# A change to a kernel

A Trainium2 kernel in raw Bass. Each change is traced through the code before it is run; then its result is given, and at the end why.

## The kernel

This version passes the check below. Parts that the changes do not touch are left out, as marked.

~~~python
import concourse.bass as bass
from concourse import mybir
from contextlib import ExitStack
import math
import numpy as np
BATCH, TOKENS, DIM = 8, 512, 128
P = 128
TILES = TOKENS // P
A_HEADS = 16
A_HDIM = DIM // A_HEADS
DEPTH, HEADS, HDIM, WINDOW = 6, 16, 64, 32
INNER = HEADS * HDIM
FF = int(DIM * 4 * 2 / 3)
PAIRS = HEADS // 2
KEYS = 2 * WINDOW
# ... lines 16 to 22 left out
def constants():
    f = np.float32
    out = {"ident": np.eye(P, dtype=f)}
# ... lines 26 to 32 left out
    for g in range(4):
        for hh in range(4):
            for d in range(A_HDIM):
                src, dst = A_HDIM * (4 * g + hh) + d, 32 * hh + d
# ... lines 37 to 55 left out
    b = np.arange(KEYS)[None, :]
# ... lines 57 to 59 left out
    out["masks"] = m.astype(mybir.dt.np(mybir.dt.bfloat16))
    return out
LAST_STEP = NT + 6
def ring_order():
    out = []
    for g in range(-1, LAST_STEP + 1):
        mine = [("V0", g - 1), ("V1", g - 1), ("O0", g - 2), ("O1", g - 2), ("T0", g), ("T1", g), ("T2", g), ("T3", g),
                ("P0", g - 1), ("P1", g - 1)]
        out += [(name, k) for name, k in mine if 0 <= k < NT]
    return out
RING = {fill: i for i, fill in enumerate(ring_order())}
def program(nc, t_in, out):
    f32, f32r, bf16 = mybir.dt.float32, mybir.dt.float32r, mybir.dt.bfloat16
    ALU, ACT, AX = mybir.AluOpType, mybir.ActivationFunctionType, mybir.AxisListType
    def need(eng, sem, value):
        if not isinstance(value, int) or value > 0:
            eng.wait_ge(sem, value)
    ctx = ExitStack()
    with ctx:
        def alloc(stack):
            return (lambda n, s, d=f32: stack.enter_context(nc.sbuf_tensor(n, s, d)),
                    lambda n, s, d=f32: stack.enter_context(nc.psum_tensor(n, s, d)),
                    lambda n: stack.enter_context(nc.semaphore(n)))
        sb, _, _ = alloc(ctx)
        resT = sb("resT", [P, BATCH, TOKENS])
# ... lines 85 to 97 stand in the diff
RSQRT_PARTS = 2
RSQRT_STEPS = 1 + 4 + 3
def rsqrt(nc, dve, x, y, t, sem, base):
    first_guess(nc, x, y, sem)
    cubic(nc, dve, x, y, t, sem, base)
    newton(nc, dve, x, y, t, sem, base)
    dve.wait_ge(sem, base + RSQRT_STEPS)
def first_guess(nc, x, y, sem):
    i32, ALU = mybir.dt.int32, mybir.AluOpType
    nc.vector.tensor_scalar(y.bitcast(i32), x.bitcast(i32), -0.5, float(0x5F3759DF), ALU.mult, ALU.add).then_inc(sem, 1)
def cubic(nc, dve, x, y, t, sem, base):
    ALU = mybir.AluOpType
    dve.wait_ge(sem, base + 1)
    nc.vector.tensor_tensor(t, y, y, ALU.mult).then_inc(sem, 1)
    dve.wait_ge(sem, base + 2)
    nc.vector.scalar_tensor_tensor(t, t, CUBIC, x, ALU.mult, ALU.mult).then_inc(sem, 1)
    dve.wait_ge(sem, base + 3)
    nc.vector.scalar_tensor_tensor(t, t, -1.25 / CUBIC, t, ALU.add, ALU.mult).then_inc(sem, 1)
    dve.wait_ge(sem, base + 4)
    nc.vector.scalar_tensor_tensor(y, t, 1.875, y, ALU.add, ALU.mult).then_inc(sem, 1)
def newton(nc, dve, x, y, t, sem, base):
    ALU = mybir.AluOpType
    dve.wait_ge(sem, base + 5)
    nc.vector.tensor_tensor(t, y, y, ALU.mult).then_inc(sem, 1)
    dve.wait_ge(sem, base + 6)
# ... lines 123 to 145 stand in the diff
        mine = [("h", batch_at(s, H_AT)), ("q", batch_at(s, Q_AT)), ("qr", batch_at(s, QR_AT)),
                ("k", batch_at(s, K_AT)), ("kr", batch_at(s, KR_AT)), ("v", batch_at(s, V_AT)),
                ("stackq", group_at(s, STACKQ_AT)), ("stackk", group_at(s, STACKK_AT)),
                ("stack2", group_at(s, STACK2_AT)), ("turn", group_at(s, TURN_AT)), ("back", group_at(s, BACK_AT)),
                ("y", batch_at(s, Y_AT)), ("yt", batch_at(s, YT_AT)), ("h2", batch_at(s, H2_AT))]
        out += [(name, k) for name, k in mine if k is not None]
    return out
BY_VECTOR = ("q", "qr", "k", "kr", "turn", "back", "yt")
GEN = {fill: i for i, fill in enumerate(gen_order())}
GEN_ACT = {fill: i for i, fill in enumerate(f for f in gen_order() if f[0] not in BY_VECTOR)}
GEN_DVE = {fill: i for i, fill in enumerate(f for f in gen_order() if f[0] in BY_VECTOR)}
GEN_LIST = gen_order()
# ... lines 158 to 168 stand in the diff
    with ctx:
        sb, ps, sem = alloc(ctx)
        xtok = sb("xtok", [P, BATCH * TILES, DIM])
        w_raw = sb("w_raw", [P, 4, P])
        wT = sb("wT", [P, 6, P])
        wmod = sb("wmod", [P, 6, P])
        c_row = sb("c_row", [BATCH, P])
        cT = sb("cT", [P, BATCH])
        sgn = sb("sgn", [P, 2, BATCH])
        rope = sb("rope", [P, 4, TOKENS])
# ... lines 179 to 184 stand in the diff
        rstd = sb("rstd", [P, TILES])
        var = sb("var", [P, TILES])
        var_t = sb("var_t", [P, TILES])
        xn = sb("xn", [P, TILES, P])
        hT = sb("hT", [P, TOKENS])
        ahead_mod = sb("ahead_mod", [P, 2])
        after_mod = sb("after_mod", [P, 4])
        rot1 = sb("rot1", [P, 2, TOKENS])
        rot2 = sb("rot2", [P, 2, TOKENS])
        qk_hi = sb("qk_hi", [P, 2, 2, TOKENS], f32r)
        qk_lo = sb("qk_lo", [P, 2, 2, TOKENS], f32r)
        qG = sb("qG", [P, Q_HOMES, TOKENS], f32r)
        kG = sb("kG", [P, K_HOMES, 4, TOKENS], f32r)
        q2 = sb("q2", [P, 2, TOKENS], f32r)
        negmax = sb("negmax", [P, 2, TILES, P])
        wo_rows = sb("wo_rows", [P, 4, P])
        values = sb("values", [P, 2, TILES, A_HEADS, 32])
        probT = sb("probT", [P, 3, 4, TOKENS])
# ... lines 203 to 205 left out
        oN = sb("oN", [P, GROUPS, TOKENS])
        yT = sb("yT", [P, TOKENS])
        tm = [ps(f"tm{i}", [P, TOKENS]) for i in range(3)]
        km = [ps(f"km{i}", [P, TOKENS]) for i in range(2)]
# ... lines 210 to 214 left out
        mod_p = sem("mod_p"); mod_e = sem("mod_e"); mod_d = sem("mod_d"); sel_d = sem("sel_d")
        rot_w = sem("rot_w"); vec_e = sem("vec_e"); vec_z = sem("vec_z"); clear_d = sem("clear_d"); clear_k = sem("clear_k"); wo_p = sem("wo_p"); wo_d = sem("wo_d")
        st = sem("st"); passed = sem("passed"); rstd_d = sem("rstd_d"); nrm = sem("nrm"); ahead_d = sem("ahead_d"); after_d = sem("after_d")
        g_fill = sem("g_fill"); g_act = sem("g_act"); g_dve = sem("g_dve")
        rope_a = sem("rope_a"); hi_d = sem("hi_d"); lo_d = sem("lo_d")
        tm_full = sem("tm_full"); max_d = sem("max_d"); km_full = sem("km_full"); exp_d = sem("exp_d")
# ... lines 221 to 225 left out
        xv = t_in["L0_attn_x"].rearrange("b (t p) d -> p (b t) d", p=P)
        @block.sync
        def _(sp):
            sp.dma_start(c_row[:, :], t_in["L0_c"]).then_inc(loaded, 16)
            for i, w in enumerate(("Wq", "Wk", "Wv", "Wo")):
                sp.dma_start(w_raw[:, i, :], t_in["L0_attn_" + w]).then_inc(loaded, 16)
            sp.dma_start(ident[:, :], t_in["ident"]).then_inc(loaded, 16)
            sp.dma_start(masks[:, :], t_in["masks"]).then_inc(loaded, 16)
            sp.dma_start(wmod[:, :, :], t_in["L0_wmod"].rearrange("k (m f) -> k m f", m=6)).then_inc(loaded, 16)
            sp.dma_start(rows[:, 0:P], t_in["L0_ffn_ln_g"]).then_inc(loaded, 16)
            sp.dma_start(rows[:, P:2 * P], t_in["L0_ffn_ln_b"]).then_inc(loaded, 16)
            sp.dma_start(rows[:, 2 * P:3 * P], t_in["L0_ffn_b2"]).then_inc(loaded, 16)
            sp.dma_start(rows[:, 3 * P:], t_in["L0_ffn_b1"]).then_inc(loaded, 16)
            sp.dma_start(rope[:, :, :], t_in["a_rope"]).then_inc(loaded, 16)
            sp.dma_start(sel_raw[:, :, :], t_in["a_sel"].rearrange("p g s f -> p (g s) f")).then_inc(loaded, 16)
            sp.dma_start(one[:, :], t_in["a_one"]).then_inc(loaded, 16)
            sp.dma_start(xtok[:, :, :], xv).then_inc(x_in, 16)
            for b in range(BATCH):
                sp.wait_ge(g_dve, GEN_DVE["yt", b] + 1)
                tiles = slice(b * TILES, (b + 1) * TILES)
                sp.dma_start(x_attended[:, tiles, :], xtok[:, tiles, :]).then_inc(kept, 16)
# ... lines 247 to 251 left out
        def _(pe):
            pe.wait_ge(loaded, NLOAD)
            for i in range(4):
                nc.tensor.transpose(tm[0][:, i * P:(i + 1) * P], w_raw[:, i, :], ident[:, :])
            nc.tensor.transpose(tm[1][:, 0:BATCH], c_row[:, :], ident[0:BATCH, 0:BATCH]).then_inc(tr_w, 1)
            for i, (o, w) in enumerate(pieces):
                last = nc.tensor.transpose(tm[2][0:w, 8 * i:8 * i + DEPTH], rows[:, o:o + w],
                                           ident[0:DEPTH, 0:DEPTH])
            last.then_inc(tr_v, 1)
            pe.wait_ge(ev_w, 1)
            for g in range(4):
                last = nc.tensor.matmul(tm[0][:, g * P:(g + 1) * P], sel_raw[:, 5 * g + 4, :], wT[:, 3, :], start=True, stop=True)
            last.then_inc(wo_p, 1)
            pe.wait_ge(silu_d, 1)
            for m in range(6):
                last = nc.tensor.matmul(gen[0][:, m * BATCH:(m + 1) * BATCH], wmod[:, m, :], cT[:, :],
                                        start=True, stop=True)
# ... lines 269 to 275 stand in the diff
            def begin(name, k):
                i = GEN[name, k]
                if i >= 2:
                    user = GEN_LIST[i - 2]
                    if user[0] in BY_VECTOR:
                        pe.wait_ge(g_dve, GEN_DVE[user] + 1)
                    else:
                        pe.wait_ge(g_act, GEN_ACT[user] + 1)
                return gen[i % 2]
            def four_turns(bank, src):
                for j in range(TILES):
                    last = nc.tensor.transpose(bank[:, j * P:(j + 1) * P], src(j), ident[:, :])
                last.then_inc(g_fill, 1)
# ... lines 289 to 299 left out
            def stack(bank, gr, c, stop):
                b, g = divmod(gr, GROUPS)
                nc.tensor.matmul(bank[:, :], sel[:, 5 * g + 2 * c, :], qk_hi[:, b % 2, c, :], start=True, stop=False)
                return nc.tensor.matmul(bank[:, :], sel[:, 5 * g + 2 * c + 1, :], qk_lo[:, b % 2, c, :], start=False, stop=stop)
            def stack_rows(name, gr, c):
                bank = begin(name, gr)
                if c == 0:
                    pe.wait_ge(lo_d, 2 * (gr // GROUPS) + 1)
                else:
                    pe.wait_ge(lo_d, 2 * (gr // GROUPS) + 2)
                stack(bank, gr, c, True).then_inc(g_fill, 1)
            def stack_with_max(gr):
                bank = begin("stack2", gr)
                stack(bank, gr, 0, False)
                pe.wait_ge(max_d, PER * (gr + 1))
                for j in range(TILES):
                    last = nc.tensor.matmul(bank[:, j * P:(j + 1) * P], negmax[:, gr % 2, j, :], ident[:, :],
                                            start=False, stop=(j == TILES - 1))
# ... lines 318 to 345 stand in the diff
                    pe.wait_ge(g_act, GEN_ACT["v", b] + 1)
                pe.sem_inc(pe_passed, 1)
                width = TOKENS - k * P
                for hh in range(4):
                    last = nc.tensor.matmul(po[32 * hh:32 * hh + 32, k * P:TOKENS], values[:, b % 2, k, 4 * g + hh, :],
                                            probT[:, (4 * gr + k) % 3, hh, 0:width], start=(k == 0), stop=True,
                                            skip_group_check=True)
                last.then_inc(w_done, 1)
            for s in A_SLOTS:
                b = batch_at(s, H_AT)
                if b is not None:
                    bank = begin("h", b)
                    pe.wait_ge(nrm, TILES * (NORMS.index(("h", b)) + 1))
                    four_turns(bank, lambda j: xn[:, j, :])
                for name, off, w in (("q", Q_AT, 0), ("qr", QR_AT, 4), ("k", K_AT, 1), ("kr", KR_AT, 5)):
                    if batch_at(s, off) is not None:
                        project(name, batch_at(s, off), w)
                if batch_at(s, V_AT) is not None:
                    value_rows(batch_at(s, V_AT))
                if group_at(s, STACKQ_AT) is not None:
                    stack_rows("stackq", group_at(s, STACKQ_AT), 0)
                if group_at(s, STACKK_AT) is not None:
                    stack_rows("stackk", group_at(s, STACKK_AT), 1)
                if group_at(s, STACK2_AT) is not None:
                    stack_with_max(group_at(s, STACK2_AT))
                gr = group_at(s, TURN_AT)
# ... lines 372 to 375 left out
                gr = group_at(s, BACK_AT)
# ... lines 377 to 380 left out
                b = batch_at(s, Y_AT)
                if b is not None:
                    bank = begin("y", b)
                    pe.wait_ge(g_dve, GEN_DVE["back", GROUPS * b + GROUPS - 1] + 1)
                    for g in range(GROUPS):
                        last = nc.tensor.matmul(bank[:, :], wo_rows[:, g, :], oN[:, g, :], start=(g == 0), stop=(g == GROUPS - 1))
                    last.then_inc(g_fill, 1)
                b = batch_at(s, YT_AT)
                if b is not None:
                    bank = begin("yt", b)
                    pe.wait_ge(g_act, GEN_ACT["y", b] + 1)
                    four_turns(bank, lambda j: yT[:, j * P:(j + 1) * P])
                b = batch_at(s, H2_AT)
                if b is not None:
                    bank = begin("h2", b)
                    pe.wait_ge(nrm, TILES * (NORMS.index(("h2", b)) + 1))
                    four_turns(bank, lambda j: xn[:, j, :])
                if 0 <= s < NU:
# ... lines 399 to 407 stand in the diff
            nc.scalar.activation(wT[:, 0:4, :], tm[0][:, :].rearrange("p (i f) -> p i f", i=4), ACT.Copy).then_inc(ev_w, 1)
# ... lines 409 to 414 stand in the diff
            def filled(name, k):
                act.wait_ge(g_fill, GEN[name, k] + 1)
                return gbank(name, k)
            for s in A_SLOTS:
                b = batch_at(s, H_AT + 1)
                if b is not None:
                    bank = filled("h", b)
                    act.wait_ge(ahead_d, b + 1)
                    nc.scalar.activation(hT[:, :], bank[:, :], ACT.Identity, bias=ahead_mod[:, 0:1],
                                         scale=ahead_mod[:, 1:2]).then_inc(g_act, 1)
                b = batch_at(s, V_AT + 1)
                if b is not None:
                    bank = filled("v", b)
                    need(act, w_done, 16 * (b - 1))
                    nc.scalar.activation(values[:, b % 2, :, :, 0:A_HDIM], bank[:, :].rearrange(
                        "p (t h d) -> p t h d", t=TILES, h=A_HEADS), ACT.Copy).then_inc(g_act, 1)
                gr = group_at(s, STACKQ_AT + 1)
                if gr is not None:
                    bank = filled("stackq", gr)
                    nc.scalar.activation(qG[:, gr % Q_HOMES, :], bank[:, :], ACT.Copy).then_inc(g_act, 1)
                for hh in range(4):
                    gr = group_at(s, STACKK_AT + 1 + hh)
                    if gr is not None:
                        bank = filled("stackk", gr)
                        if gr < K_HOMES:
                            act.wait_ge(clear_k, gr + 1)
                        r = slice(32 * hh, 32 * hh + 32)
                        last = nc.scalar.activation(kG[r, gr % K_HOMES, hh, :], bank[r, :], ACT.Identity, bias=one[r, 0:1])
                        if hh == 3:
                            last.then_inc(g_act, 1)
                gr = group_at(s, STACK2_AT + 1)
                if gr is not None:
                    bank = filled("stack2", gr)
                    nc.scalar.activation(q2[:, gr % 2, :], bank[:, :], ACT.Copy).then_inc(g_act, 1)
                b = batch_at(s, Y_AT + 1)
                if b is not None:
                    bank = filled("y", b)
                    act.wait_ge(after_d, b + 1)
                    nc.scalar.activation(yT[:, :], bank[:, :], ACT.Copy, scale=after_mod[:, 0:1]).then_inc(g_act, 1)
                b = batch_at(s, H2_AT + 1)
                if b is not None:
                    bank = filled("h2", b)
                    nc.scalar.activation(resT[:, b, :], bank[:, :], ACT.Identity, bias=after_mod[:, 1:2],
                                         scale=after_mod[:, 2:3]).then_inc(g_act, 1)
                for c, off in ((0, Q_AT + 5), (1, K_AT + 5)):
                    b = batch_at(s, off)
                    if b is not None:
                        act.wait_ge(rope_a, 2 * b + c + 1)
# ... lines 463 to 469 stand in the diff
                        act.wait_ge(g_dve, GEN_DVE["back", gr - 2] + 1)
                    nc.scalar.activation(oT[:, gr % 2, :], po[:, :], ACT.Copy).then_inc(o_out, 1)
# ... lines 472 to 484 stand in the diff
            nc.gpsimd.memset(negmax[:, :, :, :], 0.0).then_inc(clear_d, 1)
            pool.wait_ge(clear_d, 2)
            nc.gpsimd.memset(values[:, :, :, :, A_HDIM:A_HDIM + 1], 1.0).then_inc(clear_d, 1)
            for s in A_SLOTS:
                for c, off in ((0, QR_AT + 2), (1, KR_AT + 2)):
                    b = batch_at(s, off)
                    if b is not None:
                        pool.wait_ge(g_dve, GEN_DVE[("qr", "kr")[c], b] + 1)
                        nc.gpsimd.tensor_tensor(rot1[:, c, :], rot1[:, c, :], rot2[:, c, :], ALU.add).then_inc(rope_a, 1)
                for c, off in ((0, Q_AT + 6), (1, K_AT + 6)):
                    b = batch_at(s, off)
                    if b is not None:
                        pool.wait_ge(hi_d, 2 * b + c + 1)
                        nc.gpsimd.tensor_tensor(qk_lo[:, b % 2, c, :], rot1[:, c, :], qk_hi[:, b % 2, c, :].bitcast(f32),
                                                ALU.subtract).then_inc(lo_d, 1)
                gr = group_at(s, TURN_AT + 2)
                if gr is not None:
# ... lines 502 to 504 left out
                    nc.gpsimd.tensor_copy(rden_w[:, gr % 2, :, :, :], rden[:, gr % 2, :, :].rearrange(
                        "p t (h o) -> p t h o", o=1).broadcast_to([P, TILES, 4, 32])).then_inc(wide_d, 1)
        @block.vector
        def _(dve):
            nc.vector.memset(vecs[:, :, :], 0.0).then_inc(vec_z, 1)
            for g in range(K_HOMES):
                nc.vector.memset(kG[:, g, :, :].bitcast(f32), 0.0).then_inc(clear_k, 1)
# ... lines 512 to 519 left out
            for i, (o, w) in enumerate(pieces):
                nc.vector.tensor_copy(vecs[0:w, i, :], tm[2][0:w, 8 * i:8 * i + DEPTH]).then_inc(vec_e, 1)
            dve.wait_ge(mod_p, 1)
            nc.vector.tensor_copy(mod[:, :, :], gen[0][:, 0:6 * BATCH].rearrange("p (m b) -> p m b", m=6)).then_inc(mod_e, 1)
            dve.wait_ge(mod_e, 1)
            both = mod[:, 1:5:3, :]
            gates = mod[:, 2:6:3, :]
# ... lines 527 to 537 left out
            def norm(name, b, part):
                i = NORMS.index((name, b))
                base, root = 9 * i, RSQRT_STEPS * i
                if part == 0:
                    for j in range(TILES):
                        nc.vector.bn_stats(stats[:, j:j + 1, :], xtok[:, b * TILES + j:b * TILES + j + 1, :]).then_inc(st, 1)
                if part == 1:
# ... lines 545 to 551 left out
                    dve.wait_ge(st, base + 9)
                    first_guess(nc, var[:, :], rstd[:, :], rstd_d)
                if part == 2:
                    cubic(nc, dve, var[:, :], rstd[:, :], var_t[:, :], rstd_d, root)
                if part == 3:
                    newton(nc, dve, var[:, :], rstd[:, :], var_t[:, :], rstd_d, root)
                if part == 4:
                    dve.wait_ge(rstd_d, root + RSQRT_STEPS)
                    if i:
                        dve.wait_ge(g_fill, GEN[NORMS[i - 1]] + 1)
                    for j in range(TILES):
                        nc.vector.tensor_scalar(xn[:, j:j + 1, :], xtok[:, b * TILES + j:b * TILES + j + 1, :], mv[:, j, 0:1],
                                                rstd[:, j:j + 1], ALU.subtract, ALU.mult).then_inc(nrm, 1)
            def filled(name, k):
# ... lines 566 to 579 stand in the diff
                    b = batch_at(s, off + 1)
                    if b is not None:
                        bank = filled(("q", "qr", "k", "kr")[2 * c + r], b)
                        need(dve, lo_d, 2 * (b - 1) + c + 1)
                        nc.vector.tensor_tensor((rot1, rot2)[r][:, c, :], bank[:, :], rope[:, 2 * c + r, :],
                                                ALU.mult).then_inc(g_dve, 1)
                gr = group_at(s, TURN_AT + 1)
                if gr is not None:
                    bank = filled("turn", gr)
                    need(dve, wide_d, gr - 1)
                    nc.vector.reciprocal(rden[:, gr % 2, :, :], bank[:, :].rearrange(
                        "p (t h d) -> p t h d", t=TILES, h=4)[:, :, :, A_HDIM]).then_inc(g_dve, 1)
                gr = group_at(s, BACK_AT + 1)
                if gr is not None:
                    bank = filled("back", gr)
                    if gr >= GROUPS:
                        dve.wait_ge(g_fill, GEN["y", gr // GROUPS - 1] + 1)
                    nc.vector.tensor_tensor(oN[:, gr % GROUPS, :], oT[:, gr % 2, :], bank[:, :], ALU.mult).then_inc(g_dve, 1)
                b = batch_at(s, Y_AT - 1)
                if b is not None:
                    if b:
                        dve.wait_ge(g_act, GEN_ACT["h2", b - 1] + 1)
                    nc.vector.tensor_copy(after_mod[:, :].rearrange("p (m o) -> p m o", o=1),
                                          mod[:, 2:6, b:b + 1]).then_inc(after_d, 1)
                b = batch_at(s, YT_AT + 1)
                if b is not None:
                    bank = filled("yt", b)
                    xb = xtok[:, b * TILES:(b + 1) * TILES, :]
                    nc.vector.tensor_tensor(xb, bank[:, :].rearrange("p (t f) -> p t f", t=TILES), xb, ALU.add).then_inc(g_dve, 1)
# ... lines 609 to 624 stand in the diff
    ALU, ACT, AX = mybir.AluOpType, mybir.ActivationFunctionType, mybir.AxisListType
    ctx = ExitStack()
    with ctx:
        sb, ps, sem = alloc(ctx)
        w_raw = sb("wqkv_raw", [P, WCHUNK])
        w_hi = sb("wqkv_hi", [P, 2, QKV], f32r)
        w_lo = sb("wqkv_lo", [P, 2, QKV], f32r)
        wo = sb("wo", [P, PAIRS, DIM])
        w1 = sb("w1", [P, 2 * FF])
        w2 = sb("w2", [P, 3, DIM])
        vec = sb("vec", [P, VECS])
        rope0 = sb("rope0", [P, 2, TILES, 2, HDIM])
        rope = sb("rope_b", [P, 2, TILES, 2, HDIM])
# ... lines 638 to 649 left out
        prob = [sb(f"prob_b{i}", [P, PAIRS, 2, KEYS]) for i in range(2)]
# ... lines 651 to 665 left out
        scr = ps("scr", [P, 2, PAIRS, KEYS])
# ... lines 667 to 685 left out
        wqkv = t_in["L0_ffn_Wqkv"]
# ... lines 687 to 694 left out
        def seq_at(g, lag):
            n, r = divmod(g - lag, TILES)
# ... lines 697 to 704 left out
        def _(sp):
            sp.dma_start(rope0[:, :, :, :, :], t_in["b_rope"]).then_inc(consts_in, 16)
            def load_qks(layer):
                for c, name in enumerate(("L0_ffn_q_scale", "L0_ffn_k_scale")):
                    sp.dma_start(qks[:, c, :], t_in[name][layer:layer + 1, :].broadcast_to([P, HDIM])).then_inc(qks_in, 16)
            def load_wo(layer):
                sp.dma_start(wo[:, :, :], t_in["L0_ffn_Wo"][layer, :, :].rearrange("(c p) f -> p c f", p=P)).then_inc(wo_in, 16)
            def load_w1(layer):
                sp.dma_start(w1[:, :], t_in["L0_ffn_W1"][layer, :, :]).then_inc(w1_in, 16)
            def load_w2(layer):
                w2v = t_in["L0_ffn_W2"]
                sp.dma_start(w2[:, 0:2, :], w2v[layer, 0:2 * P, :].rearrange("(c p) f -> p c f", p=P)).then_inc(w2_in, 16)
                sp.dma_start(w2[0:FF - 2 * P, 2, :], w2v[layer, 2 * P:FF, :]).then_inc(w2_in, 16)
            def load_chunk(i):
                layer, s = divmod(i, BATCH)
# ... lines 720 to 729 left out
            for k in range(NT):
                n, j = divmod(k, TILES)
# ... lines 732 to 757 left out
        def _(pe):
            pe.wait_ge(zeroed, 6)
            def begin(name, k):
                i = RING[name, k]
                need(pe, ring_free, i - 1)
# ... lines 763 to 771 left out
            def project(c, k):
                q, j = divmod(k, TILES)
# ... lines 774 to 786 left out
            def values(k, b):
                q, j = divmod(k, TILES)
# ... lines 789 to 793 left out
            def transpose_qk(k, i):
                half, c = divmod(i, 2)
# ... lines 796 to 798 left out
                for p in range(4):
                    o = (4 * half + p) * P
                    last = nc.tensor.transpose(bank[:, p * P:(p + 1) * P], rc[:, k % 2, c, o:o + P], ident[:, :])
                last.then_inc(ring_full, 1)
            def mask_scores(k):
                need(pe, sub_done, k)
                for s in range(2):
                    mask = win_mask[k % TILES].rearrange("p (o k) -> p o k", o=1).broadcast_to([P, PAIRS, KEYS])
                    nc.tensor.matmul(scr[:, s, :, :], ident_bf, mask, start=True, stop=True)
            def score(k, half):
# ... lines 809 to 811 left out
                for p in range(4 * half, 4 * half + 4):
                    for b in range(2):
                        for w in range(4):
                            s = b ^ (w // 2)
                            rows = slice(64 * b, 64 * b + 64)
                            last = nc.tensor.matmul(
                                scr[32 * w:32 * w + 32, s, p, :], qT[rows, p, 32 * w:32 * w + 32],
                                kT[rows, p, j * P + 32 * w:j * P + 32 * w + KEYS],
# ... lines 820 to 822 left out
            def transpose_probs(k, i):
# ... lines 824 to 826 left out
                for p in range(4):
                    last = nc.tensor.transpose(bank[:, p * P:(p + 1) * P],
                                               prob[k % 2][:, 4 * i + p, :, :].rearrange("p s k -> p (s k)"), ident[:, :])
                last.then_inc(ring_full, 1)
            def weigh(k, half):
                if half == 0:
                    begin("O0", k)
                    begin("O1", k)
                    pe.wait_ge(ring_free, RING["P1", k] + 1)
                    pe.wait_ge(moved, (k + 1) * 7 * 16)
                banks = [ring_bank(f"O{i}", k)[:, :].rearrange("p (q k) -> p q k", q=PAIRS) for i in range(2)]
                pe.sem_inc(pe_passed, 1)
                last = [None, None]
                for p in range(4 * half, 4 * half + 4):
                    for odd in range(2):
                        for i in range(2):
                            for s in range(2):
                                b, w = s ^ i, 2 * i + odd
                                m = (1 - odd) * 2 + b - 1
                                v = vown[:, k % 2, 0, p, :] if m < 0 else vmoved[:, m, p, :]
                                last[i] = nc.tensor.matmul(
                                    banks[i][64 * b:64 * b + 64, p, 32 * odd:32 * odd + 32],
                                    v[64 * s:64 * s + 64, :], pT[64 * s:64 * s + 64, p, 32 * w:32 * w + 32],
                                    start=True, stop=True)
                if half:
                    for i in range(2):
                        last[i].then_inc(ring_full, 1)
# ... lines 854 to 872 left out
            def spread(n, g):
                pe.wait_ge(spread_done, n + 1)
                proj_emptied(0, g + 1)
                for i in range(TILES):
                    last = nc.tensor.transpose(proj_bank(0, 0)[:, i * P:(i + 1) * P], dev[:, i, :], ident[:, :])
# ... lines 878 to 890 left out
            for g in STEPS:
# ... lines 892 to 917 left out
                if tile(g - 2):
                    weigh(g - 2, 0)
                    weigh(g - 2, 1)
# ... lines 921 to 967 left out
        def _(act):
            act.wait_ge(zeroed, 6)
            def stage_hi(n, half):
                if n >= BATCH:
                    act.wait_ge(res_done, n - BATCH + 1)
                for rows, col, tok, width in stage[half]:
                    nc.scalar.activation(xa_hi[rows, col:col + width], resT[rows, n % BATCH, tok:tok + width],
                                         ACT.Copy).then_inc(x_hi_done, 1)
            def split_hi(i, src):
                layer, s = divmod(i, BATCH)
                nc.scalar.activation(w_hi[:, layer % 2, s * WCHUNK:(s + 1) * WCHUNK], src, ACT.Copy).then_inc(w_hi_done, 1)
            def empty(name, k, dst, src):
                act.wait_ge(ring_full, RING[name, k] + 1)
                nc.scalar.activation(dst, src, ACT.Copy).then_inc(ring_free, 1)
            def by_pair(name, k, q):
                return ring_bank(name, k)[:, :].rearrange("p (q k) -> p q k", q=q)
            def squares_of(c, k):
                act.wait_ge(proj_full, 2 * k + c + 1)
                need(act, ss_done, 2 * k + c - 1)
                nc.scalar.activation(squares[:, c, :], proj[c][:, :], ACT.Square).then_inc(sq_done, 1)
            def qk_out(k, i):
                half, c = divmod(i, 2)
# ... lines 990 to 992 left out
            def values_out(k, b):
                if b == 0:
                    need(act, moved, k * 7 * 16)
# ... lines 996 to 998 left out
            def attention_out(k, i):
                n, j = divmod(k, TILES)
                if i == 0 and j % 2 == 0:
                    need(act, attn_full, 2 * (n - 1) + j // 2 + 1)
# ... lines 1003 to 1011 left out
            for g in STEPS:
# ... lines 1013 to 1054 left out
                if seq_at(g, 5) is not None:
                    n = seq_at(g, 5)
                    act.wait_ge(attn_added, 2 * n + 2)
                    need(act, centred, n)
                    nc.scalar.activation(xs[0:64, :], resT[0:64, n % BATCH, :], ACT.Copy).then_inc(xs_done, 1)
                    nc.scalar.activation(xs[64:P, 1:TOKENS], resT[64:P, n % BATCH, 0:TOKENS - 1], ACT.Copy).then_inc(xs_done, 1)
# ... lines 1061 to 1064 left out
                if tile(g):
                    act.wait_ge(sub_done, g + 1)
                    pr = prob[g % 2][:, :, :, :]
                    nc.scalar.activation(pr, pr, ACT.Exp).then_inc(exp_done, 1)
# ... lines 1069 to 1072 left out
        def _(pool):
# ... lines 1074 to 1080 left out
            def split_lo(i, src):
                layer, s = divmod(i, BATCH)
# ... lines 1083 to 1086 left out
            def load_vec(layer):
                nc.gpsimd.tensor_copy(vec[:, :], vecs[:, :, layer]).then_inc(vec_done, 1)
            def stage_lo(n, half):
                count = 4 * n + 2 * half
                for i, (rows, col, tok, width) in enumerate(stage[half]):
                    pool.wait_ge(x_hi_done, count + i + 1)
                    need(pool, x_lo_done, count + i)
                    nc.gpsimd.tensor_tensor(xa_lo[rows, col:col + width], resT[rows, n % BATCH, tok:tok + width],
                                            xa_hi[rows, col:col + width].bitcast(f32), ALU.subtract).then_inc(x_lo_done, 1)
                pool.wait_ge(x_lo_done, count + 2)
            def make_rope(half, n):
                tiles = slice(2 * half, 2 * half + 2)
                need(pool, turned_done, n * 8 - 4 + 4 * half)
                pool.wait_ge(qks_in, 32 * (n // BATCH + 1))
                nc.gpsimd.tensor_tensor(rope[:, 0, tiles, :, :], rope0[:, 0, tiles, :, :],
                                        qks[:, :, :].rearrange("p (o c) d -> p o c d", o=1).broadcast_to([P, 2, 2, HDIM]), ALU.mult).then_inc(rope_done, 1)
                for s in range(2):
                    h, o = slice(32 * s, 32 * s + 32), slice(32 - 32 * s, 64 - 32 * s)
                    nc.gpsimd.tensor_tensor(rope[:, 1, tiles, :, h], rope0[:, 1, tiles, :, h],
                                            qks[:, :, o].rearrange("p (o c) d -> p o c d", o=1).broadcast_to([P, 2, 2, HDIM // 2]), ALU.mult).then_inc(rope_done, 1)
# ... lines 1107 to 1109 left out
            def scale_heads(c, k):
# ... lines 1111 to 1113 left out
                nc.gpsimd.tensor_tensor(dst, dst, rnorm[:, k % 2, c * HEADS:(c + 1) * HEADS].rearrange(
                    "p (h o) -> p h o", o=1).broadcast_to([P, HEADS, HDIM]), ALU.mult).then_inc(unit_done, 1)
# ... lines 1116 to 1118 left out
            for t in range(-1, LAST_STEP + 1):
# ... lines 1120 to 1134 left out
                if seq_at(t, 10) is not None:
                    n = seq_at(t, 10)
                    pool.wait_ge(ffn_read, n + 1)
                    nc.gpsimd.tensor_tensor(resT[:, n % BATCH, :], xc[:, :], resT[:, n % BATCH, :], ALU.add).then_inc(res_done, 1)
# ... lines 1139 to 1142 left out
                if tile(t - 1):
# ... lines 1144 to 1146 left out
                    nc.gpsimd.tensor_tensor(
                        pr, pr, rinv[:, :, :].rearrange("p q (s o) -> p q s o", o=1).broadcast_to([P, PAIRS, 2, KEYS]),
                        ALU.mult).then_inc(prob_done, 1)
        @block.vector
        def _(dve):
            dve.wait_ge(zeroed, 6)
            dve.wait_ge(consts_in, 16)
            def turns_of(c, k):
                n, j = divmod(k, TILES)
# ... lines 1156 to 1160 left out
                need(dve, unit_done, u - 3)
                nc.vector.tensor_tensor(
                    rc[:, k % 2, c, :].rearrange("p (h d) -> p h d", h=HEADS),
                    proj[c][:, :].rearrange("p (h d) -> p h d", h=HEADS),
                    rope[:, 0, j, c:c + 1, :].broadcast_to([P, HEADS, HDIM]), ALU.mult).then_inc(straight_done, 1)
                need(dve, add_done, u - 1)
                tab = rope[:, 1, j, c, :].rearrange("p (o s d) -> p o s d", o=1, s=2)
                nc.vector.tensor_tensor(rs[:, c, :].rearrange("p (h s d) -> p h s d", h=HEADS, s=2), src[:, :, ::-1, :],
                                        tab.broadcast_to([P, HEADS, 2, HDIM // 2]), ALU.mult).then_inc(turned_done, 1)
            def square_sums(c, k):
                dve.wait_ge(sq_done, 2 * k + c + 1)
                if c == 0:
                    need(dve, rn_done, k * RSQRT_STEPS)
                nc.vector.tensor_reduce(sums[:, c * HEADS:(c + 1) * HEADS],
                                        squares[:, c, :].rearrange("p (h d) -> p h d", h=HEADS),
                                        AX.X, ALU.add).then_inc(ss_done, 1)
            def norms_of(k, m):
# ... lines 1178 to 1188 left out
                if tile(k):
                    dve.wait_ge(clamp_done, k + 1)
                    need(dve, unit_done, 2 * k - 2)
                rsqrt(nc, dve, sums[:, lo:hi], rnorm[:, k % 2, lo:hi], rtmp[:, lo:hi], rn_done, i * RSQRT_STEPS)
            def widen_deviation(k):
                nc.vector.tensor_copy(dev, rnorm[:, k % 2, 2 * HEADS:].rearrange("p (t o) -> p t o", o=1)
                                      .broadcast_to([P, TILES, P])).then_inc(spread_done, 1)
            def add_attention(n, half):
                cols = HALVES[half]
                dve.wait_ge(attn_full, 2 * n + half + 1)
                nc.vector.tensor_tensor(resT[:, n % BATCH, cols], proj_bank(0, 1 - half)[:, cols], resT[:, n % BATCH, cols],
# ... lines 1200 to 1207 left out
            for g in STEPS:
# ... lines 1209 to 1212 left out
                if tile(g):
                    dve.wait_ge(scr_full, g + 1)
                    nc.vector.tensor_reduce(rmax[:, :, :], scr[:, :, :, :], AX.X, ALU.max).then_inc(max_done, 1)
                    dve.wait_ge(max_done, g + 1)
                    nc.vector.tensor_tensor(
                        prob[g % 2][:, :, :, :].rearrange("p q s k -> p s q k"), scr[:, :, :, :],
                        rmax[:, :, :].rearrange("p s (q o) -> p s q o", o=1).broadcast_to([P, 2, PAIRS, KEYS]),
# ... lines 1220 to 1230 left out
                if tile(g):
                    dve.wait_ge(exp_done, g + 1)
                    nc.vector.tensor_reduce(rsum[:, :, :], prob[g % 2][:, :, :, :], AX.X, ALU.add).then_inc(sum_done, 1)
                if seq_at(g, 2) is not None:
                    add_attention(seq_at(g, 2), 0)
                if tile(g):
                    dve.wait_ge(sum_done, g + 1)
                    need(dve, prob_done, g)
                    nc.vector.reciprocal(rinv[:, :, :], rsum[:, :, :]).then_inc(inv_done, 1)
                if seq_at(g, 5) is not None:
                    n = seq_at(g, 5)
                    dve.wait_ge(mean_full, n + 1)
                    need(dve, res_done, n)
# ... lines 1244 to 1252 left out
def part_c(nc, out, alloc, need, x_attended, resT, ident, mod):
# ... lines 1254 to 1256 left out
    with ctx:
        sb, ps, sem = alloc(ctx)
# ... lines 1259 to 1264 left out
        def _(act):
            for b in range(BATCH):
                nc.scalar.activation(resT[:, b, :], resT[:, b, :], ACT.Copy, scale=mod[:, 5, b:b + 1]).then_inc(scaled, 1)
        @block.tensor
        def _(pe):
            for b in range(BATCH):
                pe.wait_ge(scaled, b + 1)
                need(pe, added, b - 1)
                for j in range(TILES):
                    last = nc.tensor.transpose(yt[b % 2][:, j * P:(j + 1) * P], resT[:, b, j * P:(j + 1) * P], ident[:, :])
# ... lines 1275 to 1283 left out
        def _(sp):
            for b in range(BATCH):
                tiles = slice(b * TILES, (b + 1) * TILES)
                sp.dma_start(xtok[:, tiles, :], x_attended[:, tiles, :]).then_inc(x_back, 16)
# ... lines 1288 to 1310 left out
~~~

## The check

Each version is built for the chip and then run in the instruction-level simulator with its race detector on. The run must end, and the outputs must be finite and agree with the reference within bounds. A version can fail by a data race, a semaphore race, a deadlock, NaN or inf, wrong values, a read of memory that it has not written, or a refusal by the build. The simulator fills memory that was never written with NaN and refuses most reads of bytes that still belong to an earlier tile. The race detector takes semaphore waits and drains, with what follows from them, as order. Queue order serves between TensorE's matmuls and transposes, except in the row-tile case below; on another engine it does not order a compute instruction's write after an earlier compute instruction's read, whatever the distance. It also counts as data races, when nothing orders them, two engines on one PSUM bank and 32-partition quadrant, reads included; two matmuls from different row tiles of one tiling mode into one bank and quadrant; and two Pool instructions in which different Q7 cores both read or both write the same 16 partitions, the cores being counted from each operand's start partition. A wait on an engine's compute instruction covers its earlier compute instructions. Most reads of SBUF or PSUM bytes last written under another tensor's name are refused, padding included.

## Change 1, to the kernel above

~~~diff
--- before.py
+++ after.py
@@ -85,13 +85,11 @@
         ident = sb("ident", [P, P])
         masks = sb("masks", [P, 2 * KEYS + 3 * P], bf16)
         win_mask = [masks[:, KEYS:2 * KEYS]] + [masks[:, 0:KEYS]] * (TILES - 1)
-        causal_mask = masks[:, 2 * KEYS:2 * KEYS + P]
-        causal_keys = masks[:, 2 * KEYS + P:2 * KEYS + 2 * P]
         ident_bf = masks[:, 2 * KEYS + 2 * P:2 * KEYS + 3 * P]
         mod = sb("mod", [P, 6, BATCH])
         vecs = sb("vecs", [P, VECS, DEPTH])
         x_attended = nc.dram_tensor("x_attended", (P, BATCH * TILES, DIM), f32, kind="Internal").ap()
-        part_a(nc, t_in, alloc, need, x_attended, resT, ident, masks, causal_mask, causal_keys, ident_bf, mod, vecs)
+        part_a(nc, t_in, alloc, need, x_attended, resT, ident, masks, mod, vecs)
         part_b(nc, t_in, alloc, need, resT, ident, win_mask, ident_bf, vecs)
         part_c(nc, out, alloc, need, x_attended, resT, ident, mod)
 CUBIC = math.sqrt(0.375)
@@ -123,23 +121,27 @@
     nc.vector.scalar_tensor_tensor(t, t, -0.5, x, ALU.mult, ALU.mult).then_inc(sem, 1)
     dve.wait_ge(sem, base + 7)
     nc.vector.scalar_tensor_tensor(y, t, 1.5, y, ALU.add, ALU.mult).then_inc(sem, 1)
-UNITS = A_HEADS * TILES
 GROUPS = A_HEADS // 4
+ROWS = [(0, 0, 4), (1, 0, 2), (1, 2, 2)] + [(j, hh, 1) for j in (2, 3) for hh in range(4)]
+KEYED = [(k, hh, 1) for k in (0, 1) for hh in range(4)] + [(2, 0, 2), (2, 2, 2), (3, 0, 4)]
+ENDS = [4, 8, 10, 11]
+PER = len(ROWS)
+UNITS = GROUPS * PER
 NU = BATCH * UNITS
 NG = BATCH * GROUPS
-PER = 4 * TILES
-LAG = PER + 8
-A_SLOTS = range(-66, NU + 64)
+LAG = PER + 5
+A_SLOTS = range(-48, NU + 48)
 def batch_at(s, off):
     b, r = divmod(s - off, UNITS)
     return b if r == 0 and 0 <= b < BATCH else None
 def group_at(s, off):
     g, r = divmod(s - off, PER)
     return g if r == 0 and 0 <= g < NG else None
-H_AT, Q_AT, QR_AT, K_AT, KR_AT, V_AT = -53, -49, -47, -45, -43, -35
-STACKQ_AT, STACKK_AT, STACK2_AT, TURN_AT, BACK_AT = -11, -9, 18, 46, 52
+H_AT, Q_AT, QR_AT, K_AT, KR_AT, V_AT = -39, -34, -32, -31, -29, -24
+STACKQ_AT, STACKK_AT, STACK2_AT, TURN_AT, BACK_AT = -8, -6, 13, 31, 37
+WEIGH_AFTER = 1
 Q_HOMES, K_HOMES = 2, 3
-Y_AT, YT_AT, H2_AT = 107, 111, 122
+Y_AT, YT_AT, H2_AT = 75, 78, 87
 def gen_order():
     out = []
     for s in A_SLOTS:
@@ -158,11 +160,11 @@
 def norm_order():
     out = []
     for s in A_SLOTS:
-        mine = [("h", batch_at(s, -66)), ("h2", batch_at(s, 113))]
+        mine = [("h", batch_at(s, -48)), ("h2", batch_at(s, 79))]
         out += [(name, b) for name, b in mine if b is not None]
     return out
 NORMS = norm_order()
-def part_a(nc, t_in, alloc, need, x_attended, resT, ident, masks, causal_mask, causal_keys, ident_bf, mod, vecs):
+def part_a(nc, t_in, alloc, need, x_attended, resT, ident, masks, mod, vecs):
     f32, f32r, bf16 = mybir.dt.float32, mybir.dt.float32r, mybir.dt.bfloat16
     ALU, ACT, AX = mybir.AluOpType, mybir.ActivationFunctionType, mybir.AxisListType
     ctx = ExitStack()
@@ -179,6 +181,8 @@
         sel_raw = sb("sel_raw", [P, 20, P])
         sel = sb("sel", [P, 20, P], f32r)
         one = sb("one", [P, 1])
+        mask_r = sb("mask_r", [P, 3 * P], f32r)
+        causal_mask, causal_keys, ident_r = mask_r[:, 0:P], mask_r[:, P:2 * P], mask_r[:, 2 * P:3 * P]
         rows = sb("rows", [DEPTH, 3 * P + 2 * FF])
         stats = sb("stats", [P, TILES, 6])
         mv = sb("mv", [P, TILES, 2])
@@ -269,7 +273,7 @@
             last.then_inc(mod_p, 1)
             pe.wait_ge(mod_d, 5)
             pe.wait_ge(rot_w, 4)
-            pe.wait_ge(sel_d, 1)
+            pe.wait_ge(sel_d, 2)
             pe.wait_ge(vec_e, VECS)
             pe.wait_ge(wo_d, 1)
             pe.wait_ge(clear_d, 3)
@@ -318,28 +322,33 @@
                 last.then_inc(g_fill, 1)
             def scores(u):
                 gr, i = divmod(u, PER)
-                j, hh = divmod(i, 4)
+                j, hh, n = ROWS[i]
                 if i == 0:
                     pe.wait_ge(g_act, GEN_ACT["stackk", gr] + 1)
                 need(pe, max_d, u - 2)
                 pe.sem_inc(pe_passed, 1)
-                bank, width = tm[u % 3], (j + 1) * P
-                nc.tensor.matmul(bank[:, 0:width], qG[:, gr % Q_HOMES, j * P:width], kG[:, gr % K_HOMES, hh, 0:width], start=True, stop=False)
-                nc.tensor.matmul(bank[:, j * P:width], ident_bf, causal_mask, start=False, stop=True).then_inc(tm_full, 1)
+                width = (j + 1) * P
+                bank = tm[u % 3][:, 0:n * width].rearrange("p (h w) -> p h w", h=n)
+                nc.tensor.matmul(bank, qG[:, gr % Q_HOMES, j * P:width], kG[:, gr % K_HOMES, hh:hh + n, 0:width], start=True, stop=False)
+                nc.tensor.matmul(bank[:, :, j * P:width], ident_r, causal_mask.rearrange("p (o k) -> p o k", o=1).broadcast_to(
+                    [P, n, P]), start=False, stop=True).then_inc(tm_full, 1)
             def scores_by_key(u):
                 gr, i = divmod(u, PER)
-                k, hh = divmod(i, 4)
+                k, hh, n = KEYED[i]
                 if i == 0:
                     pe.wait_ge(g_act, GEN_ACT["stack2", gr] + 1)
                 need(pe, exp_d, u - 1)
                 pe.sem_inc(pe_passed, 1)
-                bank, width = km[u % 2], TOKENS - k * P
-                nc.tensor.matmul(bank[:, 0:width], kG[:, gr % K_HOMES, hh, k * P:(k + 1) * P], q2[:, gr % 2, k * P:TOKENS],
-                                 start=True, stop=False)
-                nc.tensor.matmul(bank[:, 0:P], ident_bf, causal_keys, start=False, stop=True).then_inc(km_full, 1)
+                width = TOKENS - k * P
+                bank = km[u % 2][:, 0:n * width].rearrange("p (h w) -> p h w", h=n)
+                for m in range(n):
+                    nc.tensor.matmul(bank[:, m, :], kG[:, gr % K_HOMES, hh + m, k * P:(k + 1) * P], q2[:, gr % 2, k * P:TOKENS],
+                                     start=(m == 0), stop=False)
+                nc.tensor.matmul(bank[:, :, 0:P], ident_r, causal_keys.rearrange("p (o k) -> p o k", o=1).broadcast_to(
+                    [P, n, P]), start=False, stop=True).then_inc(km_full, 1)
             def weigh(gr, k):
                 b, g = divmod(gr, GROUPS)
-                pe.wait_ge(exp_d, PER * gr + 4 * k + 4)
+                pe.wait_ge(exp_d, PER * gr + ENDS[k])
                 if k == 0:
                     need(pe, o_out, gr)
                 if k == 0 and g == 0:
@@ -399,9 +408,10 @@
                     scores(s)
                 if 0 <= s - LAG < NU:
                     scores_by_key(s - LAG)
-                gr, i = divmod(s - LAG - 6, PER)
-                if i % 4 == 0 and 0 <= gr < NG:
-                    weigh(gr, i // 4)
+                for k in range(TILES):
+                    gr = group_at(s, LAG + ENDS[k] + WEIGH_AFTER)
+                    if gr is not None:
+                        weigh(gr, k)
         @block.scalar
         def _(act):
             act.wait_ge(tr_w, 1)
@@ -409,6 +419,7 @@
             nc.scalar.activation(cT[:, :], tm[1][:, 0:BATCH], ACT.Silu).then_inc(silu_d, 1)
             act.wait_ge(loaded, NLOAD)
             nc.scalar.activation(sel[:, :, :], sel_raw[:, :, :], ACT.Copy).then_inc(sel_d, 1)
+            nc.scalar.activation(mask_r[:, :], masks[:, 2 * KEYS:2 * KEYS + 3 * P], ACT.Copy).then_inc(sel_d, 1)
             act.wait_ge(wo_p, 1)
             nc.scalar.activation(wo_rows[:, :, :], tm[0][:, :].rearrange("p (i f) -> p i f", i=4), ACT.Copy).then_inc(wo_d, 1)
             act.wait_ge(clear_d, 3)
@@ -463,7 +474,7 @@
                         if b >= 2:
                             act.wait_ge(g_fill, GEN["stack2", GROUPS * (b - 1) - 1] + 1)
                         nc.scalar.activation(qk_hi[:, b % 2, c, :], rot1[:, c, :], ACT.Copy).then_inc(hi_d, 1)
-                gr = group_at(s, LAG + 19)
+                gr = group_at(s, LAG + PER + WEIGH_AFTER + 1)
                 if gr is not None:
                     act.wait_ge(w_done, 4 * gr + 4)
                     if gr >= 2:
@@ -472,13 +483,13 @@
                 u = s - LAG
                 if 0 <= u < NU:
                     gr, i = divmod(u, PER)
-                    k, hh = divmod(i, 4)
+                    k, hh, n = KEYED[i]
                     if hh == 0:
                         need(act, w_done, 4 * gr + k - 2)
                     act.wait_ge(km_full, u + 1)
                     width = TOKENS - k * P
-                    nc.scalar.activation(probT[:, (4 * gr + k) % 3, hh, 0:width], km[u % 2][:, 0:width],
-                                         ACT.Exp).then_inc(exp_d, 1)
+                    nc.scalar.activation(probT[:, (4 * gr + k) % 3, hh:hh + n, 0:width],
+                                         km[u % 2][:, 0:n * width].rearrange("p (h w) -> p h w", h=n), ACT.Exp).then_inc(exp_d, 1)
         @block.gpsimd
         def _(pool):
             nc.gpsimd.memset(values[:, :, :, :, :], 0.0).then_inc(clear_d, 1)
@@ -566,14 +577,14 @@
                 dve.wait_ge(g_fill, GEN[name, k] + 1)
                 return gbank(name, k)
             for s in A_SLOTS:
-                b = batch_at(s, -63)
+                b = batch_at(s, -46)
                 if b is not None:
                     if b:
                         dve.wait_ge(g_act, GEN_ACT["h", b - 1] + 1)
                     nc.vector.tensor_copy(ahead_mod[:, :].rearrange("p (m o) -> p m o", o=1),
                                           mod[:, 0:2, b:b + 1]).then_inc(ahead_d, 1)
                 for part in range(5):
-                    b = batch_at(s, -66 + 2 * part)
+                    b = batch_at(s, -48 + 2 * part)
                     if b is not None:
                         norm("h", b, part)
                 for c, r, off in ((0, 0, Q_AT), (0, 1, QR_AT), (1, 0, K_AT), (1, 1, KR_AT)):
@@ -609,16 +620,18 @@
                     dve.wait_ge(g_dve, GEN_DVE["yt", b] + 1)
                     dve.sem_inc(passed, 1)
                 for part in range(5):
-                    b = batch_at(s, 113 + part)
+                    b = batch_at(s, 79 + part)
                     if b is not None:
                         norm("h2", b, part)
                 if 0 <= s < NU:
                     gr, i = divmod(s, PER)
-                    j, hh = divmod(i, 4)
+                    j, hh, n = ROWS[i]
                     if i == 0 and gr >= 2:
                         dve.wait_ge(g_fill, GEN["stack2", gr - 2] + 1)
                     dve.wait_ge(tm_full, s + 1)
-                    nc.vector.tensor_reduce(negmax[:, gr % 2, j, 32 * hh:32 * hh + 1], tm[s % 3][:, 0:(j + 1) * P], AX.X, ALU.max,
+                    width = (j + 1) * P
+                    nc.vector.tensor_reduce(negmax[:, gr % 2, j, 32 * hh:32 * (hh + n):32],
+                                            tm[s % 3][:, 0:n * width].rearrange("p (h w) -> p h w", h=n), AX.X, ALU.max,
                                             negate=True).then_inc(max_d, 1)
 def part_b(nc, t_in, alloc, need, resT, ident, win_mask, ident_bf, vecs):
     f32, f32r, bf16 = mybir.dt.float32, mybir.dt.float32r, mybir.dt.bfloat16
~~~

### Trace

1. Hunks in order.
 - The bf16 views `causal_mask` and `causal_keys` and three `part_a` arguments go.
 - `PER` 16→11, `UNITS` 64→44, `LAG` 24→16, `NU` 352, `A_SLOTS` -48..399; all offsets change, with new tables `ROWS`, `KEYED`, `ENDS`.
 - The `norm_order` offsets become -48 and 79.
 - New SBUF `mask_r` (f32r, 1536 B).
 - PE waits `sel_d` 2.
 - `scores` and `scores_by_key` are batched over heads (tm, km banks, `exp_d`); `weigh` takes its `exp_d` count from `ENDS`.
 - Weigh slots change.
 - ACT makes `mask_r`, moves the po evacuation and widens Exp.
 - DVE moves the norms and `ahead_mod`, and reduces n heads into strided `negmax`.

2. Tables. `ROWS` has 1+2+8=11 entries, covering 4 heads for each j. `KEYED` has 8+2+1=11; its cumulative ends are 4, 8, 10, 11, equal to `ENDS`. Columns n*width: j=0 4*128=512, j=1 2*256=512, j=2 384, j=3 512; by key 512, 384, 2*256, 1*512. Each is at most one 2 KiB bank.

3. Space. Visible allocations come to about 204 KB with rden, rden_w and oT guessed from their use; the limit is about 212,800 B. Adding 1536 B leaves over 7 KB, so it fits.

4. `mask_r`: written by ACT from `masks` after `act.wait_ge(loaded, NLOAD)`; the second `sel_d` increment is met by `pe.wait_ge(sel_d, 2)`, before any slot. Both operands of the mask matmul are f32r, written as f32r by ACT. The moving operand is a zero-step broadcast [P,n,128], the same form as `mask_scores`. No printed line of part_a still uses `ident_bf`; lines 289 to 299 and 372 to 380 are unseen.

5. Does `start=(m == 0)` lose data? For k=2, m=0 clears the bank's bits and writes columns 0..255. m=1 has no start, finds clear bits at 256..511 and overwrites. The mask matmul then adds at 0..127 and 256..383, where bits are set. Had m=1 started, the mask add over head 0 would overwrite; it does not. The PSUM page of the Trainium skill gives exactly this idiom: first_mm only on the first, groups on disjoint columns. For k=3, 4*128 columns are written, then all masked. Whether the group check objects to a non-start matmul on fresh columns of an open bank is not printed.

6. `scores`: stationary qG tile j, moving `kG[:, home, hh:hh+n, 0:width]`, one start over n*width; the mask lands at `j*P:width` of each head. The reduce over [P,n,w] yields [P,n]; the output `32*hh:32*(hh+n):32` gives 0,32,64,96 for j=0, and 64,96 for (1,2,2), and one element for n=1. That matches the old columns.

7. Gen fill order. Slots mod 44: h 5, q 10, qr 12, k 13, kr 15, v 20, y 31, yt 34, h2 43; stackq 3,14,25,36; stackk 5,16,27,38; stack2 2,13,24,35; turn 9,20,31,42; back 4,15,26,37. Do counters match fill order? DVE empties all at +1 in gen order. ACT does too, except stackk, whose increment comes at +4 (9,20,31,42). ACT fills between: h at 5 precedes stackk in both orders, v 20 and y 31 empty at 21 and 32. No inversion.

8. Can `begin` deadlock? A fill at slot t is emptied in slot t+1, after the reduce or Exp of slot t, so fill i must lie in a later slot than fill i-2. No slot holds over two fills (5, 13, 15, 20, 31 hold two). Tight run: qr 12, k 13, stack2 13, stackq 14, kr 15, back 15, stackk 16; each i-2 lies in an earlier slot. After stackk, fill i+2 must be at +4 or later: q at 10 after 5, turn at 20 after 16 (exactly +4, behind v), y at 31 after 27, h2 at 43 after 38. At +4 ACT needs only PE slot +3. It progresses.

9. kG, three homes. Group gr's ACT write follows the stackk fill at PE slot 11gr-6. The last reader of that home, `scores_by_key` of group gr-3, is at 11(gr-3)+16+10 = 11gr-7. One slot apart, issued before the fill; `act.wait_ge(g_fill, GEN[name, k] + 1)` covers earlier PE instructions. qG: last read 11gr-12, fill 11gr-8. q2: last read 11gr+4, fill 11gr+13. negmax: `GEN["stack2", gr - 2]` at 11gr-9 precedes DVE slot 11gr. All ordered.

10. tm: `need(pe, max_d, u - 2)` frees bank u-3. km: `exp_d` u-1 frees u-2. One increment per unit still holds.

11. probT. Every k has exactly one `hh == 0` entry. Index 4gr+k waits for w_done 4gr+k-2, i.e. weigh index minus 3. With weigh at LAG+5, 9, 11, 12: k=0 needs (gr-1,1) at LAG-2, ACT at LAG+0; k=1 needs LAG+0 by LAG+4; k=2 needs LAG+1 by LAG+8; k=3 needs LAG+5 by LAG+10. Weigh order stays monotone. `exp_d` of 11gr+`ENDS[k]` is met at ACT slot LAG+ENDS-1.

12. po and oT. ACT evacuates at LAG+13, after weigh k=3 at LAG+12; the next weigh k=0 is at LAG+16, needing `o_out`. oT reuse waits back gr-2, emptied at 11gr+16, ACT at 11gr+29. turn at 31 follows. oN: y(b-1) at 44b+31, back evacuation at 44b+38. y at 75 needs back emptied at 71.

13. values: `need(act, w_done, 16 * (b - 1))` needs PE slot 44b-27, ACT is at 44b-23. qk_hi: needs stack2 at 44b-42, ACT at 44b-29. Rope chain for q: DVE -31, Pool -30, ACT -29, Pool -28; for k: -28, -27, -26, -25; stackq at -8.

14. Norms mod 44: h2 parts 35..39, h parts 40,42,0,2,4; they do not overlap, so `st` and `rstd_d` bases hold. h2 part 4 at 83 needs h(b+2) filled at 49; h part 4 at 92 needs h2 at 87. yt's evacuation and h2 part 0 now share slot 79: does bn_stats read xtok too early? `dve.wait_ge(g_dve, GEN_DVE["yt", b] + 1)` stands between them. after_mod: needs h2 emptied at 44+44b, written at 74+44b.

15. Ends. The last event is the h2 evacuation, 88+308=396, below 400. The first is norm h at -48. No event is cut off.

16. Weighing: no fault is found. The riskiest access is the kG home rewrite, one slot behind its last reader, closed by the `g_fill` wait in `filled("stackk", gr)`. Residual doubt is the group check's view of the non-start matmul and the unseen lines. The forecast is a pass.

Verdict before the run: it passes the check (chance of passing: 82 in 100).

### Result

The version passed the check. It also gave the right result on a Trainium2 chip.

## Why change 1 passed

A near version failed with a data race:

~~~text
PsumBankConflict: PSUM bank conflict (core 0): PE WRITE(gen1) and the earlier Activation READ(gen1) both use PSUM bank 7, partitions 64-95, and nothing orders them: the earlier instruction is Activation instruction #85 and engine PE is only synchronized with Activation instructions through #84.
Prior Instruction I-5357 : ACT Activation wait:S[g_fill]>=32 out=[dt.float32r@kG_set+398336:[[6144, 32], [1, 512]]] in=[dt.float32@gen1_set+32768:[[512, 32], [1, 512]], dt.float32@one_set+64:[[1, 32], [1, 1]], 1, 0] func=ActivationFunctionType.Identity 
[cut]
~~~

From that version to this one (the hunks that bear on the fault; 7 others are left out):

~~~diff
--- before.py
+++ after.py
@@ -140,9 +138,9 @@
     g, r = divmod(s - off, PER)
     return g if r == 0 and 0 <= g < NG else None
-H_AT, Q_AT, QR_AT, K_AT, KR_AT, V_AT = -37, -34, -32, -31, -29, -24
-STACKQ_AT, STACKK_AT, STACK2_AT, TURN_AT, BACK_AT = -8, -6, 13, 31, 36
+H_AT, Q_AT, QR_AT, K_AT, KR_AT, V_AT = -39, -34, -32, -31, -29, -24
+STACKQ_AT, STACKK_AT, STACK2_AT, TURN_AT, BACK_AT = -8, -6, 13, 31, 37
 WEIGH_AFTER = 1
 Q_HOMES, K_HOMES = 2, 3
-Y_AT, YT_AT, H2_AT = 74, 77, 87
+Y_AT, YT_AT, H2_AT = 75, 78, 87
 def gen_order():
     out = []
~~~

The delicate place is the `stackk` bank. ACT empties it in four slots, and only `if hh == 3:` increments `g_act`, while `begin` takes a count from `GEN_ACT`, which follows fill order. No ACT fill issued after a `stackk` fill may be emptied before that increment.

In the near version `H_AT` is -37. `stackk` 5 is filled in slot 49 and `h` 2 in slot 51. ACT empties `h` first in slot 52, ahead of the `hh` = 2 read, so its increment supplies the count that `begin` expects from `stackk`. `turn` 2 in slot 53 is fill 33. It takes the bank of fill 31 and can write while the `hh` = 2 read is unfinished.

The message agrees: `g_fill` >= 32 is `stackk` 5 by recount, the bank is gen1, the partitions are 64-95, and PE is ordered only through #84. It does not name the writer; `turn` 2 is the likely one.

Here `H_AT` = -39 puts `h` 2 in slot 49 ahead of `stackk` 5, and both orders agree. The rule comes from the code. The PSUM page makes such an overlap a chip hazard too. The `mask_r` hunks do not bear on it.

The trace in hindsight. Step 7 decided it: it asked "Do counters match fill order?" and found `stackk` incrementing at +4 with `h`, `v` and `y` clear of that window, which recounts correctly. No conclusion is false; one factor in step 2 is, since the `KEYED` entry for k=3 is 4*128 columns, not 1*512, with the same total of 512 (step 5 has it right).

Step 16 ranks the kG home rewrite as riskiest; the near run shows that the `stackk` count was the tighter place. Step 3 rests on guessed sizes, step 4 leaves open unseen uses of `ident_bf`, and step 5 leaves open the non-start matmul on fresh columns. The passing build and run settle those, and the chip run gave the right result.

To carry over. When slot offsets move and a wait uses a count taken from fill order, check that the consumer's increments still come in that order, above all for a bank emptied over several slots with one increment at the end.
